# A change to a kernel

A Trainium2 kernel in raw Bass. Each change is traced through the code before it is run; then its result is given, and at the end why.

## The inputs

The reference program's inputs, by name, type and shape:

~~~text
x: float32 [3327, 256]
adj: int32 [3327, 3327]
L0_gnn_W: float32 [256, 256]
L0_gnn_r: float32 [512, 1]
L0_ffn_gate_w: float32 [256, 8]
L0_ffn_gate_b: float32 [8]
L0_ffn_W1: float32 [8, 256, 512]
L0_ffn_b1: float32 [8, 512]
L0_ffn_W2: float32 [8, 512, 256]
L0_ffn_b2: float32 [8, 256]
L1_gnn_weight: float32 [256, 256]
L1_gnn_weight_u: float32 [4, 64, 1]
L1_gnn_weight_v: float32 [4, 64, 1]
L1_gnn_bias: float32 [1, 256]
L1_gnn_proj_w: float32 [256, 256]
L1_gnn_proj_b: float32 [256]
L1_ffn_Wr: float32 [256, 8]
L1_ffn_br: float32 [8]
L1_ffn_ln_g: float32 [8, 256]
L1_ffn_ln_b: float32 [8, 256]
L1_ffn_W1: float32 [8, 256, 1024]
L1_ffn_b1: float32 [8, 1024]
L1_ffn_W2: float32 [8, 1024, 256]
L1_ffn_b2: float32 [8, 256]
~~~

## The kernel

This version passes the check below. Parts that the changes do not touch are left out, as marked.

~~~python
from contextlib import ExitStack
import concourse.bass as bass
from concourse import mybir
ALU = mybir.AluOpType
ACT = mybir.ActivationFunctionType
F32 = mybir.dt.float32
BF16 = mybir.dt.bfloat16
U8 = mybir.dt.uint8
# ... lines 9 to 14 stand in the diff
NODES = 3327
T = 26
NP = T * P
D = 256
KC = D // P
VW = 260
E = 8
EPS = 1e-5
SLOPE = 0.2
PAIRS = T // 2
RUN_TILES = 2 * T + 8
SLOT_TILES = RUN_TILES + 2
MASK_AT = 0
MASK_WORDS = NP * T // 4
V_AT = MASK_AT + MASK_WORDS
# ... lines 30 to 35 stand in the diff
    def __init__(self, heads, bins, width):
        self.H = heads
        self.HD = D // heads
        self.B = bins
        self.W = width
        self.NQ = 3 if heads > 1 else 2
        self.blocks = NP // width
        self.tail = NP - self.blocks * width
        assert self.blocks % 2 == 0 and self.tail == 2 * P
L0 = Layer(1, 64, 384)
L1 = Layer(4, 32, 384)
def program(nc, x_in, adjT, w0T, w0, r0, w1, w1T, uv1, proj_wT, bias1, proj_b1,
# ... lines 48 to 50 left out
    with ctx:
        def sb(name, shape, dt=F32):
            return ctx.enter_context(nc.sbuf_tensor(name, shape, dt))
        def sem(name):
            held.append(nc.alloc_semaphore(name=name))
            return held[-1]
# ... lines 57 to 64 left out
        arena = sb("arena", [P, ARENA])
# ... lines 66 to 75 left out
        s_all = sb("s_all", [P, 2 * 4 * T])
# ... lines 77 to 83 left out
        m_row = sb("m_row", [P, 4 * T])
# ... lines 85 to 103 left out
        x_loaded = sem("x_loaded")
        const_ready = sem("const_ready")
        mask_loaded = [sem("mask_loaded0"), sem("mask_loaded1")]
        def loads_sync(sp):
            for g in range(2):
                sp.dma_start(X[:, g * PAIRS * D:(g + 1) * PAIRS * D].rearrange("p (t d) -> p t d", d=D),
                             x_in[g * PAIRS * P:(g + 1) * PAIRS * P, :].rearrange("(t p) d -> p t d", p=P)
                             ).then_inc(x_loaded, 16)
# ... lines 112 to 114 left out
        def constants_gpsimd(pool):
# ... lines 116 to 127 left out
            pool.iota(order8[:, :], [[-1, E]], base=E, channel_multiplier=0,
                      allow_small_or_imprecise_dtypes=True).then_inc(const_ready, 1)
            pool.iota(fill_at[:, :], [[P, T]], base=0, channel_multiplier=0,
                      allow_small_or_imprecise_dtypes=True).then_inc(const_ready, 1)
            pool.iota(tile_no[:, :], [[1, SLOT_TILES]], base=0, channel_multiplier=0,
                      allow_small_or_imprecise_dtypes=True).then_inc(const_ready, 1)
            pool.memset(ones_t[:, :], 1.0).then_inc(const_ready, 1)
            pool.iota(row_id[:, :], [[P, T]], base=1, channel_multiplier=1,
                      allow_small_or_imprecise_dtypes=True).then_inc(const_ready, 1)
# ... lines 137 to 145 stand in the diff
                    pool.dma_start(mask[:, at(c * NP, NP)].rearrange("p (a n) -> p a n", a=2),
                                   adjT[at(c * P, P), :].rearrange("p (a n) -> p a n", a=2)
                                   ).then_inc(mask_loaded[slot], 16)
            load(0, 0)
            load(1, 1)
            with pool.Fori(0, PAIRS // 2 - 1) as g:
                for slot in range(2):
                    pool.wait_ge(mask_loaded[slot], 32 * g + 32)
                    load(2 * g + 2 + slot, slot)
            pool.wait_ge(mask_loaded[0], 32 * 6)
            load(PAIRS - 1, 0)
        class Attention:
            def __init__(self, L, tag):
# ... lines 159 to 186 left out
                RW = L.NQ * H * L.W
# ... lines 188 to 190 left out
                self.prob = [words(k + s * H * L.W, H * L.W) for s in range(self.slots)]
                k += self.slots * H * L.W
                if H > 1:
                    self.live = [words(k + s * H * L.W // 4, H * L.W // 4).bitcast(U8) for s in range(2)]
                    k += 2 * H * L.W // 4
# ... lines 196 to 199 left out
                self.nt = L.W // P
# ... lines 201 to 204 left out
                self.w_loaded = sem(tag + "w_loaded")
# ... lines 206 to 252 left out
                start_at_one.extend(self.tp_ready + self.vp_ready + self.xt_ready + self.vp_free + self.conv_used
                                    + self.rows_free + self.exp_used + self.prob_used + self.banks_free + [self.acc_free])
            def values_sync(self, sp):
                wc = self.w_cols
                mats = [(w0T, w0, r0), (w1, w1T, uv1)][self.L.H > 1]
                nw = self.L.H * self.L.HD
                sp.dma_start(self.wmat.rearrange("p (k n) -> p k n", n=wc)[:, :, 0:nw],
                             mats[0].rearrange("(k p) n -> p k n", p=P)).then_inc(self.w_loaded, 16)
                sp.dma_start(self.wT.rearrange("p (k n) -> p k n", n=D),
                             mats[1].rearrange("(k p) n -> p k n", p=P)).then_inc(self.w_loaded, 16)
                sp.dma_start(self.attn_vec.rearrange("p (k n) -> p k n", k=KC),
                             mats[2].rearrange("(k p) n -> p k n", p=P)).then_inc(self.w_loaded, 16)
                if self.L.H > 1:
                    sp.dma_start(self.proj.rearrange("p (k n) -> p k n", n=D),
                                 proj_wT.rearrange("(k p) n -> p k n", p=P)).then_inc(self.w_loaded, 16)
                    sp.dma_start(self.pbias[:, 0:D], bias1.partition_broadcast(P)).then_inc(self.w_loaded, 16)
                    sp.dma_start(self.pbias[:, D:2 * D], proj_b1.partition_broadcast(P)).then_inc(self.w_loaded, 16)
            def values_vector(self, v):
                L, H = self.L, self.L.H
# ... lines 272 to 284 left out
                s_cols = s_all[:, 0:2 * H * T].rearrange("p (q t) -> p t q", t=T)
# ... lines 286 to 307 left out
                with v.Fori(0, PAIRS - 1) as i:
# ... lines 309 to 313 left out
            def values_scalar(self, a):
                layer_norm_sqrt(a, self)
                with a.Fori(0, PAIRS) as i:
# ... lines 317 to 320 left out
            def values_tensor(self, pe):
                L, H = self.L, self.L.H
                pe.wait_ge(const_ready, CONSTS)
                pe.wait_ge(self.w_loaded, 48 if H == 1 else 96)
# ... lines 325 to 352 left out
                with pe.Fori(0, PAIRS - 1) as i:
# ... lines 354 to 359 left out
            def bins_vector(self, v):
                L, H, B = self.L, self.L.H, self.L.B
                sj = s_all[:, 0:H * T].rearrange("p (h t) -> p h t", t=T)
# ... lines 363 to 366 left out
                if H > 1:
                    v.tensor_scalar(neg_sj[:, 0:H * T], s_all[:, 0:H * T], -1.0, None, ALU.mult)
# ... lines 369 to 400 left out
            def count_pairs(self, eng, body):
                with eng.Fori(0, PAIRS // 2) as g:
                    for half in range(2):
                        body(2 * g + half, g, half)
                body(PAIRS - 1, PAIRS // 2, 0)
            def count_scalar(self, a):
                def body(pair, g, half):
                    a.wait_ge(mask_loaded[half], 32 * (g + 1))
                    for s in range(2):
                        a.wait_ge(self.conv_used[s], pair + 1)
                        a.copy(self.conv[s][:, 0:self.CA], mask[:, at((2 * pair + s) * NP, self.CA)]
                               ).then_inc(self.conv_a[s], 1)
                self.count_pairs(a, body)
            def count_vector(self, v):
                def body(pair, g, half):
                    v.wait_ge(mask_loaded[half], 32 * (g + 1))
                    for s in range(2):
                        v.wait_ge(self.conv_used[s], pair + 1)
                        v.tensor_copy(self.conv[s][:, self.CA:NP],
                                      mask[:, at((2 * pair + s) * NP + self.CA, NP - self.CA)]
                                      ).then_inc(self.conv_v[s], 1)
                self.count_pairs(v, body)
            def count_tensor(self, pe):
# ... lines 424 to 431 left out
                with pe.Fori(0, PAIRS) as pair:
# ... lines 433 to 441 left out
            def rows_vector(self, v):
                L, H, B = self.L, self.L.H, self.L.B
# ... lines 444 to 458 left out
                for h in range(H):
                    v.tensor_scalar(m_row[:, h * T:(h + 1) * T], found[:, h * T:(h + 1) * T], bin_w[:, h:h + 1],
                                    top_add[:, h:h + 1], ALU.mult, ALU.add).then_inc(self.top_done, 1)
                v.wait_ge(self.top_done, H)
                si = s_all[:, HT:2 * HT]
                m = m_row[:, 0:HT]
# ... lines 465 to 478 left out
            def rows_scalar(self, a):
                HT = self.L.H * T
                a.activation(d_all[:, 0:HT], s_all[:, 0:HT], ACT.Exp, scale=SLOPE)
# ... lines 482 to 496 left out
            def each_block(self, eng, body):
                with eng.Fori(0, self.L.blocks // 2) as bp:
                    for r in range(2):
                        body(2 * bp + r, bp, r, self.nt)
                body(self.L.blocks, self.L.blocks // 2, 0, self.L.tail // P)
            def attend_sync(self, sp):
                L = self.L
                q_all = qd[0:L.NQ * L.H * T, :].rearrange("(r t) p -> r (t p)", t=T)
                def body(b, bp, r, nt):
                    sp.wait_ge(self.rows_free[r], bp + 1)
                    w = nt * P
                    sp.dma_start(self.rows[r].rearrange("p (q w) -> p q w", w=L.W)[:, :, 0:w],
                                 q_all[:, at(b * L.W, w)].partition_broadcast(P)).then_inc(self.rows_loaded[r], 16)
                self.each_block(sp, body)
            def attend_scalar(self, a):
                L, H = self.L, self.L.H
                def body(b, bp, r, nt):
                    a.wait_ge(self.rows_loaded[r], 16 * (bp + 1))
                    with a.Fori(0, PAIRS) as i:
                        for s in range(2):
                            for h in range(H):
                                a.wait_ge(self.exp_used[h], b * T + 2 * i + s + 1)
                                a.activation(self.exp_bank[h][:, 0:nt * P], self.rows[r][:, h * L.W:h * L.W + nt * P],
                                             ACT.Exp, bias=s_all[:, at(h * T + 2 * i + s, 1)]
                                             ).then_inc(self.exp_ready[h], 1)
                self.each_block(a, body)
            def attend_vector(self, v):
                L, H, W = self.L, self.L.H, self.L.W
                def body(b, bp, r, nt):
                    w = nt * P
                    rows = self.rows[r]
                    with v.Fori(0, PAIRS) as i:
                        for s in range(2):
                            c = 2 * i + s
                            v.wait_ge(self.prob_used[s], b * PAIRS + i + 1)
                            for h in range(H):
                                v.wait_ge(self.exp_ready[h], b * T + c + 1)
                                v.scalar_tensor_tensor(
                                    out=self.prob[s][:, h * W:h * W + w], in0=rows[:, (H + h) * W:(H + h) * W + w],
                                    scalar=d_all[:, at(h * T + c, 1)], in1=self.exp_bank[h][:, 0:w],
                                    op0=ALU.mult, op1=ALU.max).then_inc(self.exp_used[h], 1)
                                v.scalar_tensor_tensor(
                                    out=self.live[s][:, h * W:h * W + w],
                                    in0=rows[:, (2 * H + h) * W:(2 * H + h) * W + w],
                                    scalar=neg_sj[:, at(h * T + c, 1)], in1=mask[:, at(c * NP + b * W, w)],
# ... lines 542 to 544 left out
                            pv = self.prob[s].rearrange("p (h w) -> p h w", w=W)[:, :, 0:w]
                            v.tensor_tensor(pv, pv, self.live[s].rearrange("p (h w) -> p h w", w=W)[:, :, 0:w],
# ... lines 547 to 560 left out
                    for n in range(nt):
                        t = b * self.nt + n
                        for h in range(H):
                            xh = X[:, at(t * D + h * 64, 64)]
                            last = v.scalar_tensor_tensor(out=xh, in0=bank[n][:, h * 65:h * 65 + 64],
# ... lines 566 to 570 left out
                self.each_block(v, body)
            def attend_tensor(self, pe):
                L, H, W = self.L, self.L.H, self.L.W
                cols = H * (L.HD + 1)
                def body(b, bp, r, nt):
                    pe.wait_ge(self.acc_free, b + 1)
                    for n in range(nt):
                        pe.matmul(bank[n][:, 0:cols], zeros[:, 0:P], zeros[:, 0:cols], start=True, stop=True)
                    with pe.Fori(0, PAIRS) as i:
                        for s in range(2):
                            c = 2 * i + s
                            pe.wait_ge(self.prob_ready[s], b * PAIRS + i + 1)
                            for n in range(nt):
                                for h in range(H):
                                    hw = L.HD + 1
                                    last = pe.matmul(bank[n][:, h * hw:(h + 1) * hw],
                                                     self.prob[s][:, h * W + n * P:h * W + (n + 1) * P],
                                                     V[:, at(c * VW + h * hw, hw)],
                                                     start=False, stop=False, skip_group_check=True)
                            last.then_inc(self.prob_used[s], 1)
                self.each_block(pe, body)
            def each_chunk(self, eng, body):
                with eng.Fori(0, T // 4) as i:
                    for q in range(4):
                        body(4 * i + q, q, i)
                for q in range(T % 4):
                    body(T // 4 * 4 + q, q, T // 4)
            def single_scalar(self, a):
                def body(b, bp, r, nt):
                    a.wait_ge(self.rows_loaded[r], 16 * (bp + 1))
                    def chunk(c, q, i):
                        s, used = q % 2, b * PAIRS + 2 * i + q // 2
                        a.wait_ge(self.exp_used[s], used + 1)
                        a.activation(self.exp_bank[s][:, 0:nt * P], self.rows[r][:, 0:nt * P], ACT.Exp,
                                     bias=s_all[:, at(c, 1)]).then_inc(self.exp_ready[s], 1)
                    self.each_chunk(a, chunk)
                self.each_block(a, body)
            def single_vector(self, v):
                L, W, nt_ = self.L, self.L.W, self.nt
                def larger(b, r, nt, c, q, i):
# ... lines 611 to 613 left out
                    v.scalar_tensor_tensor(out=self.prob[q][:, 0:w], in0=self.rows[r][:, W:W + w],
                                           scalar=d_all[:, at(c, 1)], in1=self.exp_bank[s][:, 0:w],
                                           op0=ALU.mult, op1=ALU.max).then_inc(self.exp_used[s], 1)
                def masked(b, nt, c, q, i):
                    w, s, used = nt * P, q % 2, b * PAIRS + 2 * i + q // 2
                    v.wait_ge(self.exp_used[s], used + 2)
                    v.tensor_tensor(self.prob[q][:, 0:w], self.prob[q][:, 0:w], mask[:, at(c * NP + b * W, w)],
# ... lines 621 to 631 left out
                def body(b, bp, r, nt, earlier_block=None):
                    larger(b, r, nt, 0, 0, 0)
                    for q in range(4):
                        larger(b, r, nt, q + 1, (q + 1) % 4, (q + 1) // 4)
                        masked(b, nt, q, q, 0)
                    if earlier_block is not None:
                        normalise(*earlier_block)
                    with v.Fori(1, T // 4) as i:
                        for q in range(4):
                            larger(b, r, nt, 4 * i + q + 1, (q + 1) % 4, i + (q + 1) // 4)
                            masked(b, nt, 4 * i + q, q, i)
                    n = T // 4
                    larger(b, r, nt, T - 1, 1, n)
                    for q in range(2):
                        masked(b, nt, 4 * n + q, q, n)
                    v.wait_ge(self.prob_ready[1], (b + 1) * 7)
                    v.sem_inc(self.rows_free[r], 1)
                B = L.blocks
                body(0, 0, 0, nt_)
                with v.Fori(0, (B - 2) // 2) as j:
                    body(2 * j + 1, j, 1, nt_, (2 * j, j, 0, nt_))
                    body(2 * j + 2, j + 1, 0, nt_, (2 * j + 1, j, 1, nt_))
                body(B - 1, B // 2 - 1, 1, nt_, (B - 2, B // 2 - 1, 0, nt_))
                body(B, B // 2, 0, L.tail // P, (B - 1, B // 2 - 1, 1, nt_))
                normalise(B, B // 2, 0, L.tail // P)
            def single_tensor(self, pe):
                L = self.L
                def body(b, bp, r, nt):
                    pe.wait_ge(self.banks_free[r], bp + 1)
                    for n in range(nt):
                        pe.matmul(bank[3 * r + n][:, 0:D + 1], zeros[:, 0:P], zeros[:, 0:D + 1], start=True,
                                  stop=True)
                    def chunk(c, q, i):
                        pe.wait_ge(self.prob_ready[q], b * (7 - q // 2) + i + 1)
                        for n in range(nt):
                            last = pe.matmul(bank[3 * r + n][:, 0:D + 1], self.prob[q][:, n * P:(n + 1) * P],
                                             V[:, at(c * VW, D + 1)], start=False, stop=False,
                                             skip_group_check=True)
                        last.then_inc(self.prob_used[q], 1)
                    self.each_chunk(pe, chunk)
                    pe.matmul(bank[3 * r][:, 0:64], zeros[:, 0:P], zeros[:, 0:64], start=False, stop=False,
                              skip_group_check=True).then_inc(self.acc_done[r], 1)
                self.each_block(pe, body)
# ... lines 675 to 679 left out
            def gelu_vector(self, v):
                with v.Fori(0, PAIRS) as i:
# ... lines 682 to 685 left out
            def gelu_sync(self, sp):
                with sp.Fori(0, PAIRS) as i:
# ... lines 688 to 692 left out
        class Signed:
            W = 512
            NT = W // P
            BLOCKS = NP // W
            STEP = 4
            STEPS = T // STEP
            HC = 65
            KW = 3 * HC
            FIRST = 6
            def __init__(self, A, tag):
                self.A, self.H = A, A.L.H
                assert self.BLOCKS == 6 and NP - 6 * self.W == self.W // 2 and T == 4 * self.STEPS + 2
# ... lines 705 to 708 left out
                self.row = [words(k + r * self.W, self.W) for r in range(2)]
                k += 2 * self.W
                sw = self.STEP * self.W // 4
                self.sign = [words(k + s * sw, sw) for s in range(2)]
                k += 2 * sw
                self.split = []
                for size in (sw, sw, sw // 2):
                    self.split.append([words(k, size), words(k + size, size)])
                    k += 2 * size
                tw = 2 * 2 * self.HC
                self.scaled = [words(k + s * tw, tw) for s in range(2)]
                k += 2 * tw
                self.sums = words(k, self.NT * 2 * self.HC)
# ... lines 722 to 727 stand in the diff
                self.first_ready = sem(tag + "first_ready")
                self.parts_used = [sem(f"{tag}parts_used{s}") for s in range(2)]
                self.row_loaded = [sem(f"{tag}row_loaded{r}") for r in range(2)]
# ... lines 731 to 737 stand in the diff
                self.bank_free = [sem(f"{tag}bank_free{r}") for r in range(2)]
                self.fold_steps = sem(tag + "fold_steps")
                self.waited = {e: sem(tag + "waited_" + e) for e in ("a", "dve", "pe", "pool")}
                start_at_one.extend(self.row_used + self.sign_used + self.split_used + self.bank_free)
            def each_block(self, eng, body):
                with eng.Fori(0, self.BLOCKS // 2) as j:
                    for r in range(2):
                        body(j, r, self.NT)
                body(self.BLOCKS // 2, 0, self.NT // 2)
            def row_sync(self, sp):
                H = self.H
                flat = qd.rearrange("r p -> (r p)")
                with sp.Fori(0, H) as h:
                    def body(j, r, nt):
                        sp.wait_ge(self.row_used[r], h * (4 - r) + j + 1)
                        sp.dma_start(self.row[r][:, 0:nt * P],
                                     flat[at(((2 * H + h) * T) * P + (2 * j + r) * self.W, nt * P)]
                                     .partition_broadcast(P)).then_inc(self.row_loaded[r], 16)
                    self.each_block(sp, body)
            def sign_scalar(self, a):
# ... lines 758 to 777 stand in the diff
                        a.wait_ge(self.sign_ready[0], b * 4 + 4)
                        a.sem_inc(self.row_used[r], 1)
                    self.each_block(a, body)
            def scale(self, eng, who, h, slot, first, last, before):
                HC, steps = self.HC, self.scale_steps[who]
                f = self.scaled[who].rearrange("p (k c x) -> p k c x", k=2, c=2)
                with eng.Fori(first, last) as i:
                    done = before + (i - first) * 5
                    vals = V[:, at(2 * i * VW, 2 * VW)].rearrange("p (c n) -> p c n", c=2)[:, :, h * HC:(h + 1) * HC]
                    out_ = self.parts[slot][:, at(2 * i * 2 * self.KW, 4 * self.KW)].rearrange(
                        "p (c k g x) -> p k c g x", c=2, k=2, g=3)
                    for kind, e in enumerate((self.exp_sj, d_all)):
# ... lines 790 to 802 left out
            def scale_gpsimd(self, pool):
                n = PAIRS - self.FIRST
                for h in range(self.H):
# ... lines 806 to 810 left out
                    self.scale(pool, 0, h, h % 2, self.FIRST if h == 0 else 0, PAIRS, before)
# ... lines 812 to 814 left out
            def split_vector(self, v):
                H, W, NT, HC = self.H, self.W, self.NT, self.HC
                v.wait_ge(self.exp_ready, 2)
                self.scale(v, 1, 0, 0, 0, self.FIRST, 0)
                v.wait_ge(self.scale_steps[1], 5 * self.FIRST)
                v.sem_inc(self.first_ready, 1)
                m32 = words(MASK_AT, MASK_WORDS).bitcast(U32)
                NW = NP // 4
                def step(b, k, c, chunks, nt, sslot, sn, slot, n_slot, nth):
                    w = nt * P // 4
                    def ring(t):
                        return t.bitcast(U32).rearrange("p (q w) -> p q w", w=W // 4)[:, 0:chunks, 0:w]
                    m = m32[:, at(c * NW, chunks * NW)].rearrange("p (q w) -> p q w", w=NW)[:, :, at(k * (W // 4), w)]
                    sg = ring(self.sign[sslot])
# ... lines 829 to 839 stand in the diff
                    st = self.fold_steps
                    v.wait_ge(self.block_done[r], h * (4 - r) + j + 1)
                    for n in range(nt):
                        last = v.tensor_reduce(self.sums[:, n * 2 * HC:(n + 1) * 2 * HC]
                                               .rearrange("p (k x) -> p k x", k=2),
                                               bank[r * NT + n][:, 0:6 * HC]
                                               .rearrange("p (k g x) -> p k x g", k=2, g=3), AXX, ALU.add)
                    last.then_inc(st, 1)
                    v.wait_ge(st, base + 1)
                    v.sem_inc(self.bank_free[r], 1)
                    s4 = self.sums[:, 0:nt * 2 * HC].rearrange("p (n k x) -> p n k x", n=nt, k=2)
                    ac = q_cols[:, 0:2 * H * T].rearrange("p (k q) -> p q k", k=2)[:, at(h * T + k * NT, nt), :]
                    v.tensor_tensor(s4, s4, ac.rearrange("p n (k o) -> p n k o", o=1).to_broadcast([P, nt, 2, HC]),
                                    ALU.mult).then_inc(st, 1)
                def add_output(h, k, j, r, nt):
                    base = (h * 7 + k) * 7
                    st = self.fold_steps
                    s4 = self.sums[:, 0:nt * 2 * HC].rearrange("p (n k x) -> p n k x", n=nt, k=2)
                    v.wait_ge(st, base + 2)
                    v.tensor_tensor(s4[:, :, 0, :], s4[:, :, 0, :], s4[:, :, 1, :], ALU.add).then_inc(st, 1)
                    v.wait_ge(st, base + 3)
                    dn = s4[:, :, 0, HC - 1]
                    v.scalar_tensor_tensor(out=den[:, 0:nt], in0=dn, scalar=0.0, in1=dn, op0=ALU.is_equal,
                                           op1=ALU.add).then_inc(st, 1)
                    v.wait_ge(st, base + 4)
                    v.reciprocal(rden[:, 0:nt], den[:, 0:nt]).then_inc(st, 1)
                    v.wait_ge(st, base + 5)
                    o = s4[:, :, 0, 0:64]
                    v.tensor_tensor(o, o, rden[:, 0:nt].rearrange("p (n o) -> p n o", o=1)
                                    .to_broadcast([P, nt, 64]), ALU.mult).then_inc(st, 1)
                    v.wait_ge(st, base + 6)
                    xh = X[:, at(k * NT * D, nt * D)].rearrange("p (n d) -> p n d", d=D)[:, :, at(h * 64, 64)]
                    v.tensor_tensor(xh, xh, o, ALU.add).then_inc(st, 1)
                    v.wait_ge(st, base + 7)
# ... lines 874 to 887 left out
                with v.Fori(0, H // 2) as hp:
                    for p in range(2):
# ... lines 890 to 892 left out
                        with v.Fori(0, 2) as j:
# ... lines 894 to 900 left out
            def products_tensor(self, pe):
                H, W, NT, KW = self.H, self.W, self.NT, self.KW
                pe.wait_ge(self.first_ready, 1)
                with pe.Fori(0, H // 2) as hp:
                    for p in range(2):
                        h = 2 * hp + p
                        def body(j, r, nt):
                            b = h * 7 + 2 * j + r
                            pe.wait_ge(self.bank_free[r], h * (4 - r) + j + 1)
                            pe.wait_ge(self.parts_ready[p], hp + 1)
                            for n in range(nt):
                                pe.matmul(bank[r * NT + n][:, 0:2 * KW], zeros[:, 0:P], zeros[:, 0:2 * KW],
                                          start=True, stop=True)
                            for st in range(self.STEPS + 1):
                                slot, nth = (st % 2, b * 3 + st // 2) if st < self.STEPS else (2, b)
                                pe.wait_ge(self.split_ready[slot], nth + 1)
                                pe.sem_inc(self.waited["pe"], 1)
                                for q in range(4 if st < self.STEPS else 2):
                                    c = st * 4 + q
                                    for n in range(nt):
                                        for kind in range(2):
                                            last = pe.matmul(
                                                bank[r * NT + n][:, kind * KW:(kind + 1) * KW],
                                                self.split[slot][kind].bitcast(F8)[:, q * W + n * P:q * W + (n + 1) * P],
                                                self.parts[p][:, (2 * c + kind) * KW:(2 * c + kind + 1) * KW],
                                                start=False, stop=False, skip_group_check=True)
                                last.then_inc(self.split_used[slot], 1)
                            pe.matmul(bank[r * NT][:, 0:64], zeros[:, 0:P], zeros[:, 0:64],
                                      start=False, stop=False, skip_group_check=True
                                      ).then_inc(self.block_done[r], 1)
                        self.each_block(pe, body)
                        pe.wait_ge(self.block_done[0], h * 4 + 4)
                        pe.sem_inc(self.parts_used[p], 1)
        class Experts:
            def __init__(self, hidden, tag, weights_at, scratch_at, second_norm):
# ... lines 936 to 1059 left out
                self.w_loaded = sem(tag + "w_loaded")
# ... lines 1061 to 1083 left out
                start_at_one.extend(self.tp_ready + self.xt_ready + self.xn_ready + self.tx_ready + self.th_ready
                                    + self.h_ready + self.ht_ready + self.y_ready + self.ry_ready + self.ry_free
                                    + self.hot_used)
            def route_sync(self, sp, gate_w, gate_b, w1m, w2m, total, ln):
# ... lines 1088 to 1098 left out
                for g in range(4):
                    n = w1m.shape[1] // 4
                    sp.dma_start(self.W1[:, g * n:(g + 1) * n], w1m[:, g * n:(g + 1) * n]).then_inc(self.w_loaded, 16)
# ... lines 1102 to 1121 left out
            def route_vector(self, v):
# ... lines 1123 to 1125 left out
                def step(ins):
                    n[0] += 1
                    ins.then_inc(r, 1)
                    v.wait_ge(r, n[0])
                with v.Fori(0, PAIRS) as i:
# ... lines 1131 to 1135 left out
                scale = rstd[:, :]
                if self.second_norm:
# ... lines 1138 to 1143 left out
                    scale = self.scale_x
# ... lines 1145 to 1147 left out
                v.scalar_tensor_tensor(out=self.shift_x, in0=mv[:, 0:T], scalar=-1.0, in1=scale, op0=ALU.mult,
# ... lines 1149 to 1204 left out
                step(v.tensor_scalar(self.part_i[:, 0:2 * T], self.slot_i, 7, None, ALU.logical_shift_right))
                step(v.tensor_scalar(self.part_i[:, 2 * T:4 * T], self.slot_i, P - 1, None, ALU.bitwise_and))
# ... lines 1207 to 1242 left out
            def route_scalar(self, a):
                layer_norm_sqrt(a, self)
                with a.Fori(0, PAIRS) as i:
# ... lines 1246 to 1253 left out
                for half in range(2):
                    with a.Fori(half * PAIRS, (half + 1) * PAIRS) as t:
                        xv = X[:, at(t * D, D)]
                        a.activation(xv, xv, ACT.Identity, scale=self.scale_x[:, at(t, 1)],
                                     bias=self.shift_x[:, at(t, 1)]).then_inc(self.x_scaled, 1)
# ... lines 1259 to 1264 left out
            def route_tensor(self, pe):
# ... lines 1266 to 1280 left out
                with pe.Fori(0, PAIRS - 1) as i:
# ... lines 1282 to 1339 left out
            def tiles_tensor(self, pe):
                HID, HC = self.HID, self.HC
# ... lines 1342 to 1353 left out
                pe.wait_ge(self.w_loaded, 16 * 4)
# ... lines 1355 to 1362 left out
                with pe.Fori(0, RUN_TILES // 4) as j:
# ... lines 1364 to 1386 left out
            def tiles_scalar(self, a):
# ... lines 1388 to 1390 left out
                with a.Fori(0, RUN_TILES // 2) as i:
# ... lines 1392 to 1400 left out
            def tiles_vector(self, v):
                HID = self.HID
                def add_bias(e, s, use):
                    v.wait_ge(self.h_ready[s], use + 2)
                    for b in range(self.HB):
                        last = v.tensor_tensor(self.hid[:, b * 512:(b + 1) * 512], bank[b][:, :],
# ... lines 1407 to 1411 left out
                with v.Fori(0, RUN_TILES // 2) as i:
# ... lines 1413 to 1428 left out
            def fold_tensor(self, pe, first, last):
                HID = self.HID
                pe.wait_ge(self.w_loaded, 16 * 4)
# ... lines 1432 to 1444 left out
            def fold_scalar(self, a):
                HID = self.HID
                with a.Fori(0, E // 2) as i:
                    for s in range(2):
# ... lines 1449 to 1453 left out
                        for k in range(KC):
                            wv = self.W1[:, at(e * (KC * HID) + k * HID, HID)]
                            a.activation(wv, wv, ACT.Identity, scale=self.ln_g[:, at(e * KC + k, 1)])
# ... lines 1457 to 1460 left out
        def layer_norm_stats(v, sems, nth=1):
            with v.Fori(0, 2) as half:
# ... lines 1463 to 1465 left out
            v.wait_ge(sems.stat, T * nth)
            st = stats[:, :].rearrange("p (t k) -> p t k", k=6)
            half_sum, half_diff, m2 = mv[:, 0:T], mv[:, T:2 * T], mv[:, 2 * T:3 * T]
            v.tensor_tensor(half_sum, st[:, :, 1], st[:, :, 4], ALU.add).then_inc(sems.aggr, 1)
            v.tensor_tensor(half_diff, st[:, :, 1], st[:, :, 4], ALU.subtract).then_inc(sems.aggr, 1)
            v.tensor_tensor(m2, st[:, :, 2], st[:, :, 5], ALU.add).then_inc(sems.aggr, 1)
            v.wait_ge(sems.aggr, 6 * nth - 3)
# ... lines 1473 to 1475 left out
            v.wait_ge(sems.aggr, 6 * nth - 1)
            v.scalar_tensor_tensor(out=m2, in0=m2, scalar=1.0 / D, in1=half_diff, op0=ALU.mult, op1=ALU.add
                                   ).then_inc(sems.aggr, 1)
            v.wait_ge(sems.aggr, 6 * nth)
            v.tensor_scalar(rstd[:, :], m2, EPS, None, ALU.add).then_inc(sems.var_ready, 1)
            v.wait_ge(sems.sd_ready, nth)
            v.reciprocal(rstd[:, :], rstd[:, :]).then_inc(sems.rstd_ready, 1)
            v.wait_ge(sems.rstd_ready, nth)
        def layer_norm_sqrt(a, sems, nth=1):
            a.wait_ge(sems.var_ready, nth)
            a.activation(rstd[:, :], rstd[:, :], ACT.Sqrt).then_inc(sems.sd_ready, 1)
        hand_over()
        A0 = Attention(L0, "a0_")
        a0_sems, a0_ones = hand_over()
        def give_ones(eng, sems):
            for free in sems:
                eng.sem_inc(free, 1)
        with nc.Block() as block:
            @block.sync
# ... lines 1495 to 1503 stand in the diff
            @block.gpsimd
            def _(pool):
                constants_gpsimd(pool)
# ... lines 1507 to 1516 stand in the diff
                v.wait_ge(x_loaded, 32)
                A0.values_vector(v)
                A0.bins_vector(v)
                A0.count_vector(v)
                A0.rows_vector(v)
            @block.scalar
            def _(a):
                A0.values_scalar(a)
                A0.count_scalar(a)
                A0.rows_scalar(a)
            @block.tensor
            def _(pe):
                A0.values_tensor(pe)
                A0.count_tensor(pe)
                A0.rows_tensor(pe)
        X0 = Experts(512, "x0_", V_AT, 38016, False)
        x0_sems, x0_ones = hand_over()
        with nc.Block() as block:
            @block.sync
            def _(sp):
                A0.attend_sync(sp)
                give_ones(sp, x0_ones)
                for t in (xs, xd, out):
                    sp.dma_start(t[NP:NP + P, :], zeros[:, :].bitcast(F32)).then_inc(spare_clean, 16)
                A0.gelu_sync(sp)
                sp.wait_ge(spare_clean, 48)
            @block.vector
            def _(v):
                A0.single_vector(v)
                A0.gelu_vector(v)
            @block.scalar
            def _(a):
                A0.single_scalar(a)
                A0.gelu_scalar(a)
            @block.tensor
            def _(pe):
                A0.single_tensor(pe)
        nc.clear_and_free_semaphores(a0_sems)
        def experts_blocks(X_, total, next_ones, gate_w, gate_b, w1m, b1m, w2m, b2m, ln=None):
            with nc.Block() as block:
                @block.sync
                def _(sp):
                    X_.route_sync(sp, gate_w, gate_b, w1m, w2m, total, ln)
                @block.gpsimd
                def _(pool):
                    X_.route_gpsimd(pool)
                @block.vector
                def _(v):
                    X_.route_vector(v)
                @block.scalar
                def _(a):
                    X_.route_scalar(a)
                @block.tensor
                def _(pe):
                    X_.route_tensor(pe)
            with nc.Block() as block:
                @block.sync
                def _(sp):
                    give_ones(sp, next_ones)
                    X_.tiles_sync(sp, b1m, b2m)
                @block.gpsimd
                def _(pool):
                    X_.tiles_gpsimd(pool, total)
                @block.vector
                def _(v):
                    X_.tiles_vector(v)
                @block.scalar
                def _(a):
                    X_.tiles_scalar(a)
                @block.tensor
                def _(pe):
                    X_.tiles_tensor(pe)
# ... lines 1589 to 1592 left out
        with nc.Block() as block:
            @block.sync
            def _(sp):
                X0.back_sync(sp)
            @block.vector
            def _(v):
                m32 = words(MASK_AT, MASK_WORDS).bitcast(U32)
                v.tensor_scalar(m32, m32, 3, None, ALU.logical_shift_left)
# ... lines 1601 to 1604 left out
        with nc.Block() as block:
            @block.sync
            def _(sp):
                give_ones(sp, q1_ones)
                A1.values_sync(sp)
                A1.rows_sync(sp)
            @block.gpsimd
            def _(pool):
                A1.bins_gpsimd(pool)
            @block.vector
            def _(v):
                A1.values_vector(v)
                A1.bins_vector(v)
                A1.count_vector(v)
                A1.rows_vector(v)
            @block.scalar
            def _(a):
                A1.values_scalar(a)
                A1.count_scalar(a)
                A1.rows_scalar(a)
            @block.tensor
            def _(pe):
                A1.values_tensor(pe)
                A1.count_tensor(pe)
                A1.rows_tensor(pe)
# ... lines 1630 to 1633 left out
        with nc.Block() as block:
            @block.sync
            def _(sp):
                with sp.If(sp.value_load(is_far[0:1, 0:1], min_val=0, max_val=1) > 0):
                    A1.attend_sync(sp)
                with sp.Else():
                    Q1.row_sync(sp)
                give_ones(sp, x1_ones)
            @block.gpsimd
            def _(pool):
                with pool.If(pool.value_load(is_far[0:1, 0:1], min_val=0, max_val=1) < 1):
                    Q1.scale_gpsimd(pool)
            @block.vector
            def _(v):
                with v.If(v.value_load(is_far[0:1, 0:1], min_val=0, max_val=1) > 0):
                    A1.attend_vector(v)
                with v.Else():
                    Q1.split_vector(v)
            @block.scalar
            def _(a):
                with a.If(a.value_load(is_far[0:1, 0:1], min_val=0, max_val=1) > 0):
                    A1.attend_scalar(a)
                with a.Else():
                    Q1.sign_scalar(a)
            @block.tensor
            def _(pe):
                with pe.If(pe.value_load(is_far[0:1, 0:1], min_val=0, max_val=1) > 0):
                    A1.attend_tensor(pe)
                with pe.Else():
                    Q1.products_tensor(pe)
# ... lines 1664 to 1718 left out
~~~

## The check

Each version is built for the chip and then run in the instruction-level simulator with its race detector on. The run must end, and the outputs must be finite and agree with the reference within bounds. A version can fail by a data race, a semaphore race, a deadlock, NaN or inf, wrong values, a read of memory that it has not written, or a refusal by the build. The simulator fills memory that was never written with NaN and refuses most reads of bytes that still belong to an earlier tile.

## Change 1, to the kernel above

~~~diff
--- before.py
+++ after.py
@@ -9,6 +9,7 @@
 I8 = mybir.dt.int8
 U32 = mybir.dt.uint32
 F8 = mybir.dt.float8e4
+F8W = mybir.dt.float8e5
 I32 = mybir.dt.int32
 AXX = mybir.AxisListType.X
 P = 128
@@ -30,6 +31,7 @@
 WORK_AT = V_AT + T * VW
 ARENA = 44184
 QUICK_REACH = 60.0
+STEEP = 2.0 ** 100
 def at(start, size):
     return bass.ds(start, size)
 class Layer:
@@ -137,9 +139,7 @@
             pool.iota(spare_row[:, :], [[1, 1]], base=NP + 1, channel_multiplier=1,
                       allow_small_or_imprecise_dtypes=True).then_inc(const_ready, 1)
         CONSTS = 10
-        def mask_loads_gpsimd(pool, weights_loaded):
-            pool.wait_ge(weights_loaded, 48)
-            pool.wait_ge(x_loaded, 32)
+        def mask_loads_gpsimd(pool):
             def load(pair, slot):
                 for half in range(2):
                     c = 2 * pair + half
@@ -722,6 +722,7 @@
                 k += self.NT * 2 * self.HC
                 assert k <= ARENA, k
                 self.exp_sj = neg_sj
+                self.steep_sj = m_row[:, 0:self.H * T]
                 self.exp_ready = sem(tag + "exp_ready")
                 self.scale_steps = [sem(tag + "scale_pool"), sem(tag + "scale_dve")]
                 self.parts_ready = [sem(f"{tag}parts_ready{s}") for s in range(2)]
@@ -731,7 +732,7 @@
                 self.row_used = [sem(f"{tag}row_used{r}") for r in range(2)]
                 self.sign_ready = [sem(f"{tag}sign_ready{s}") for s in range(2)]
                 self.sign_used = [sem(f"{tag}sign_used{s}") for s in range(2)]
-                self.differs = sem(tag + "differs")
+                self.steep_ready = sem(tag + "steep_ready")
                 self.split_ready = [sem(f"{tag}split_ready{s}") for s in range(3)]
                 self.split_used = [sem(f"{tag}split_used{s}") for s in range(3)]
                 self.block_done = [sem(f"{tag}block_done{r}") for r in range(2)]
@@ -758,20 +759,22 @@
                 H, W = self.H, self.W
                 a.activation(self.exp_sj[:, 0:H * T], s_all[:, 0:H * T], ACT.Exp).then_inc(self.exp_ready, 1)
                 a.activation(q_cols[:, 0:H * T], q_cols[:, 0:H * T], ACT.Exp).then_inc(self.exp_ready, 1)
-                with a.Fori(0, H) as h:
-                    def body(j, r, nt):
+                a.activation(self.steep_sj, s_all[:, 0:H * T], ACT.Copy, scale=STEEP).then_inc(self.steep_ready, 1)
+                a.wait_ge(self.steep_ready, 1)
+                for h in range(H):
+                    def body(j, r, nt, h=h):
                         b = h * 7 + 2 * j + r
                         def step(c, chunks, slot, nth):
                             a.wait_ge(self.sign_used[slot], nth + 1)
                             a.sem_inc(self.waited["a"], 1)
                             for q in range(chunks):
-                                last = a.activation(self.sign[slot].bitcast(I8)[:, q * W:q * W + nt * P],
-                                                    self.row[r][:, 0:nt * P], ACT.Sign,
-                                                    bias=s_all[:, at(h * T + c + q, 1)])
+                                last = a.activation(self.sign[slot].bitcast(F8W)[:, q * W:q * W + nt * P],
+                                                    self.row[r][:, 0:nt * P], ACT.Sigmoid, scale=STEEP,
+                                                    bias=self.steep_sj[:, h * T + c + q:h * T + c + q + 1],
+                                                    saturate=False)
                             last.then_inc(self.sign_ready[slot], 1)
-                            return last
                         a.wait_ge(self.row_loaded[r], (h * (4 - r) + j + 1) * 16)
-                        with a.Fori(0, self.STEPS // 2) as i:
+                        for i in range(self.STEPS // 2):
                             for s in range(2):
                                 step((2 * i + s) * 4, 4, s, b * (4 - s) + i)
                         step(T - 2, 2, 0, b * 4 + 3)
@@ -829,11 +832,9 @@
                     pos, neg = (ring(t) for t in self.split[slot])
                     v.wait_ge(self.sign_ready[sslot], sn + 1)
                     v.wait_ge(self.split_used[slot], n_slot + 1)
-                    v.scalar_tensor_tensor(out=pos, in0=sg, scalar=1, in1=sg, op0=ALU.logical_shift_right,
-                                           op1=ALU.bitwise_xor).then_inc(self.differs, 1)
-                    v.tensor_tensor(neg, sg, m, ALU.bitwise_and).then_inc(self.sign_used[sslot], 1)
-                    v.wait_ge(self.differs, nth + 1)
-                    v.scalar_tensor_tensor(out=pos, in0=pos, scalar=3, in1=m, op0=ALU.logical_shift_left,
+                    v.scalar_tensor_tensor(out=pos, in0=sg, scalar=1, in1=m, op0=ALU.logical_shift_left,
+                                           op1=ALU.bitwise_and).then_inc(self.sign_used[sslot], 1)
+                    v.scalar_tensor_tensor(out=neg, in0=sg, scalar=0x08080808, in1=m, op0=ALU.bitwise_xor,
                                            op1=ALU.bitwise_and).then_inc(self.split_ready[slot], 1)
                 def add_parts(h, k, j, r, nt):
                     base = (h * 7 + k) * 7
@@ -1495,9 +1496,6 @@
             def _(sp):
                 loads_sync(sp)
                 give_ones(sp, a0_ones[0::2])
-            @block.scalar
-            def _(a):
-                A0.values_sync(a)
             @block.tensor
             def _(pe):
                 give_ones(pe, a0_ones[1::2])
@@ -1507,10 +1505,11 @@
         with nc.Block() as block:
             @block.sync
             def _(sp):
+                A0.values_sync(sp)
                 A0.rows_sync(sp)
             @block.gpsimd
             def _(pool):
-                mask_loads_gpsimd(pool, A0.w_loaded)
+                mask_loads_gpsimd(pool)
                 A0.bins_gpsimd(pool)
             @block.vector
             def _(v):
~~~

### Trace

1. Hunks in the diff's order.
- A new dtype name `F8W` (float8e5) and a constant `STEEP = 2.0 ** 100`.
- `mask_loads_gpsimd` loses its waits on `w_loaded` (48) and `x_loaded` (32).
- `Signed` gains `steep_sj`, a view of `m_row[:, 0:H*T]`.
- Semaphore `differs` is replaced by `steep_ready`.
- `sign_scalar`: one new Copy, a wait, Python loops over h and i, and Sigmoid into fp8e5 bytes in place of Sign into int8.
- `split_vector.step`: three instructions become two. The increments of `sign_used` and `split_ready` sit on new instructions.
- `A0.values_sync` moves from the scalar queue of the first block to the sync queue of the second.

2. Mask loads. Do any bytes now arrive unguarded? The mask slots are read by `count_scalar` and `count_vector` after `wait_ge(mask_loaded[half], 32 * (g + 1))`. In `load`, each slot receives two DMAs of 16, 32 per use: trip g = 0 waits for 32 before reloading, the middle trip g = 3 waits for 128, the last trip g = 5 waits for 192, and the tail waits for `32 * 6` = 192. None of this depended on the removed waits. X is guarded by `v.wait_ge(x_loaded, 32)` in the vector queue. The mask range begins at word 0 and ends before `V_AT`. The left-out work layout holds the weights, and its exact offsets are not printed, but both kinds of data already had to coexist once loaded.

3. Moved weights. Who reads them first? `values_tensor` has `pe.wait_ge(self.w_loaded, 48 if H == 1 else 96)`, and for H = 1 exactly three DMAs give 3 × 16 = 48. The producer is now the sync queue in the same block as the wait. `rows_sync` follows it and its body is left out. The three DMAs have no wait in front, so they cannot be stuck. Other readers of `attn_vec` or `proj` stand in left-out lines. The semaphore still carries the order for TensorE.

4. `steep_sj`. `m_row` is `[P, 4 * T]` = 104 columns, and H*T = 4 × 26 = 104, so the view fits. `rows_vector` wrote `m_row` in an earlier block, and its printed uses there include `m = m_row[:, 0:HT]`. In the signed path no printed line reads `m_row` otherwise. The Copy writes it, `then_inc(self.steep_ready, 1)` and `a.wait_ge(self.steep_ready, 1)` stand before the first Sigmoid takes it as bias. The same-engine read of a fresh per-partition operand is therefore covered by a semaphore.

5. Does the new byte encoding mean the same? The Trainium skill's ScalarE page gives one fused multiply-add with a single rounding for scale and bias. Multiplying by 2^100 is exact, so equal magnitudes give exactly 0, and an ordinary fp32 difference gives a magnitude so large that Sigmoid is 0 or 1. With e5m2, 1.0 is 0x3C, 0.5 is 0x38, 0 is 0x00. The mask bytes were shifted left by 3, so the useful bit is 0x08.
- 0x3C: shifted left, bit 2 reaches bit 3, pos = 8; XOR with 8 clears bit 3, neg = 0.
- 0x38: bit 2 is 0, pos = 0; bit 3 is 1 and flips to 0, neg = 0.
- 0x00: pos = 0; neg = 8.
The carry between bytes touches bit 0 only, which the mask removes. This agrees with the old result for +1, 0 and −1.

6. The immediate `0x08080808`. It spans 25 significant bits, so an fp32 conversion would lose the low byte's bit. The skill's page on DVE scalars says that in bit-vector mode an immediate is a raw 32-bit pattern. How the builder lowers a Python integer of this size is not printed. A small risk of wrong values remains. Whether `saturate=False` is accepted is likewise not printed.

7. Loops in `sign_scalar`. STEPS = 6, so i takes 0, 1, 2. For h = 0 and the first block, b = 0: slot 0 gets nth 0, 1, 2, then 3 from the tail step; slot 1 gets 0, 1, 2. The waits `sign_used[slot] >= nth + 1` match one increment per vector step and the initial one. The last steady block, h = 3, j = 2, r = 1, has b = 26. Slot 0 then uses 26*4 + i and slot 1 uses 26*3 + i, still contiguous. `h=h` binds the Python value; j remains a register. Counts agree, with no deadlock here.

8. Dropping `differs`. The old third instruction read the first one's output, hence the wait. The new pair each reads only `sg` and `m` and writes a separate half of the split. No read-after-write between them remains. `split_ready` sits on the second. The first one's completion before it rests on the vector queue's order, as the old neg write did.

9. What does `sign_used` now promise? Old order: the first instruction read `sg` with `differs`, the second read `sg` and carried `sign_used`, and it was the last reader. New order:
`v.scalar_tensor_tensor(out=pos, in0=sg, ... ).then_inc(self.sign_used[sslot], 1)`
then
`v.scalar_tensor_tensor(out=neg, in0=sg, scalar=0x08080808, ...).then_inc(self.split_ready[slot], 1)`.
The second still reads `sg`, after the slot has been declared free.

10. Run it. `sign_used[0]` starts at 1. ScalarE fills slot 0 (nth 0, needs 1) and slot 1 (needs 1), then reaches slot 0 with nth = 1 and `a.wait_ge(self.sign_used[slot], nth + 1)`, value 2. VectorE completes pos of step 0, making it 2. ScalarE now writes `self.sign[0]` from column 0, while neg of step 0 is starting to read the same 4 × 512 bytes per partition. Is anything else between them? `row_loaded[r]` was passed at the block's start. `waited["a"]` is only incremented here. `split_ready` is awaited by TensorE, not by ScalarE. Nothing orders the write behind the neg read. The same occurs at slot 1, in a middle block and across blocks, where nth continues the count. The end-of-block wait on `sign_ready[0]` concerns writes by ScalarE itself and supplies no order either.

11. Weighing. The unordered pair is the neg read of `self.sign[slot]` by VectorE against the next Sigmoid's write by ScalarE. It exists on every schedule of the signed branch from its third step on, and a race detector has no edge to accept. Wrong values from the immediate or a refused argument are only possible. The forecast is a data race on the sign ring, provided the check's inputs take the `Q1` branch.

Verdict before the run: it fails with a data race (chance of passing: 6 in 100).

### Result

The version failed with a data race.

~~~text
RaceCondition: Single-core race (core 0)
WRITE(arena) without proper synchronization with prior op READ(arena) which is DVE instruction #1277, but this WRITE is only synchronized with DVE instructions through #1276.
Prior Instruction I-6110 : DVE TensorScalarPtr out=[dt.uint32@arena_set+41092:[[44184, 128], [1, 512]]] in=[dt.uint32@arena_set+39556:[[44184, 128], [1, 512]], 134744072, dt.uint32@arena_set:[[44184, 128], [832, 4], [1, 128]]] op0=AluOpType.bitwise_xor reverse0=False op1=AluOpType.bitwise_and reverse1=False apply_transpose=False is_tensor_scalar_addr=False is_scalar_tensor_tensor=True is_tensor_tensor_scan=False negate_second_output=False  update:S[q1_split_ready0]++1
Current Instruction I-7659 : ACT Activation out=[dt.float8e5@arena_set+158224:[[176736, 128], [1, 512]]] in=[dt.float32@arena_set+38532:[[44184, 128], [1, 512]], dt.float32@m_row_set+8:[[104, 128], [1, 1]], 1267650600228229400000000000000, 0] func=ActivationFunctionType.Sigmoid 
~~~

## Trying a fix

Steps 9 and 10 found this. I-6110 is step 0's `neg`; I-7659, with bias column 2 (byte 8) of `m_row`, overwrites words from 39556, sign slot 0. DVE #1277 must complete before `sign_used`; a wait on its `split_ready` supplies that.

~~~diff
--- before.py
+++ after.py
@@ -834,7 +834,9 @@
                     v.wait_ge(self.split_used[slot], n_slot + 1)
                     v.scalar_tensor_tensor(out=pos, in0=sg, scalar=1, in1=m, op0=ALU.logical_shift_left,
-                                           op1=ALU.bitwise_and).then_inc(self.sign_used[sslot], 1)
+                                           op1=ALU.bitwise_and)
                     v.scalar_tensor_tensor(out=neg, in0=sg, scalar=0x08080808, in1=m, op0=ALU.bitwise_xor,
                                            op1=ALU.bitwise_and).then_inc(self.split_ready[slot], 1)
+                    v.wait_ge(self.split_ready[slot], n_slot + 1)
+                    v.sem_inc(self.sign_used[sslot], 1)
                 def add_parts(h, k, j, r, nt):
                     base = (h * 7 + k) * 7
~~~

`sign_used` still rises once per step, now after both readers of `sg`. `split_ready[slot]` rises once per use, so `n_slot + 1` should equal its count, as in TensorE's wait; the left-out callers likely pass that. VectorE waits only for its own issued instruction, so no cycle arises. Remaining risks are a different `n_slot` and wrong values from the Sigmoid encoding or the wide immediate, which the message shows intact as 134744072. Passing is likely. Chance of passing: 87 in 100.

The patched version passed the check.

The pass confirms that freeing the slot after `neg` completes cures the race; the patched version was not run on a chip. VectorE gives up issuing its next step while `neg` is still running. That the left-out callers' `n_slot` matches the count was a guess, which the pass supports.

The try's "bias column 2 (byte 8)" is false. `m_row_set+8` counts fp32 elements, as its row pitch 104 does, so it is column 8, h = 0, c + q = 8.

## Why change 1 failed

The edge that frees a slot has to cover every read of it, the last one included. The message shows by its DVE counts that the edge ended one instruction short, at #1276. In the passing kernel `sign_used` sat on `v.tensor_tensor(neg, sg, m, ALU.bitwise_and)`, the last reader of `sg`.

The Trainium skill's architecture overview says engines synchronize only through semaphores and calls unsynced access a real hazard, so a chip could be harmed too (not run).

The trace in hindsight. The forecast was right, and by the real cause: steps 9 and 10 decided it, down to slot 0 and value 2.

Step 2 is false where it says "the last trip g = 5 waits for 192". `pool.Fori(0, PAIRS // 2 - 1)` is Fori(0, 5), so g ends at 4 and waits for 160. The middle trip is g = 2, which waits for 96, not g = 3, though g = 3 does wait for 128. The word "reloading" is false too: each pair lands in its own columns, `mask[:, at(c * NP, NP)]`, and `slot` picks only the semaphore. The tail's 192 is right, from six slot-0 loads, and the conclusion stands.

The failing run shows that the build accepted the immediate and the `Sigmoid` form with `saturate=False`. The patched version's pass settles their values in the simulator only.

Step 2's coexistence of masks and weights was a guess, and step 3 left readers in left-out lines. Step 8 rested the completion of `pos` on queue order. The patched version still does for TensorE's read, and the check accepted it.

To carry over. When instructions that read a ring slot are replaced or reordered, list every new reader and check that the increment freeing the slot comes after all of them have completed, since another engine's overwrite is ordered only behind the instructions that that engine's waits cover.
